# A change to a kernel

A Trainium2 kernel in Tile. Each change is traced through the code before it is run; then its result is given, and at the end why.

## The inputs

From the reference program:

~~~python
kernel_name = 'mk_gnn_preln_d4_gnn_r16_a962d7'
~~~

The reference program's inputs, by name, type and shape:

~~~text
x: float32 [6250, 128]
src: int32 [100000]
dst: int32 [100000]
edge_attr_3: float32 [100000, 3]
L0_gnn_W1: float32 [128, 128]
L0_gnn_b1: float32 [128]
L0_gnn_W2: float32 [128, 128]
L0_gnn_b2: float32 [128]
L2_gnn_W: float32 [128, 128]
L2_gnn_b: float32 [128]
L3_gnn_W1: float32 [131, 128]
L3_gnn_b1: float32 [128]
L3_gnn_W2: float32 [128, 128]
L3_gnn_b2: float32 [128]
L3_gnn_gamma: float32 [128]
L3_gnn_beta: float32 [128]
~~~

## The kernel

This version passes the check below. Parts that the changes do not touch are left out, as marked.

~~~python
from contextlib import ExitStack
import concourse.bass as bass
import concourse.tile as tile
from concourse import mybir
from concourse.masks import make_identity
F32 = mybir.dt.float32
F16 = mybir.dt.float16
I32 = mybir.dt.int32
AF = mybir.ActivationFunctionType
ALU = mybir.AluOpType
AX = mybir.AxisListType
PSUM = bass.MemoryType.PSUM
# ... lines 13 to 16 left out
NC = 49
NP = NC * P
NT = 784
NTR = 782
GT = 16
NG = NT // GT
# ... lines 23 to 27 left out
LAG = 3
# ... lines 29 to 39 left out
SB = 240
# ... lines 41 to 49 left out
AH = 7
ZG = 2 * LAG + 3
EXTRA = 0
PUMP = 1
class Gnn:
# ... lines 55 to 330 left out
        yield
        y = nd.tile([P, P], F32, name="y")
        nc.vector.scalar_tensor_tensor(y, pn, self.rd_dn[:, c:c + 1], self.b2, op0=ALU.mult, op1=ALU.add)
        nc.vector.scalar_tensor_tensor(x, y, 0.0, x, op0=ALU.max, op1=ALU.add)
        self.store_x(3, c, x)
        h = nd.tile([P, P], F32, name="hh")
        yield from self.ln_relu(h, x)
        nc.scalar.dma_start(self.h3[c * P:(c + 1) * P, :], h)
        yield
        pt = self.pn()
        nc.tensor.transpose(pt, h, self.ident)
        yield
        hT = nd.tile([P, P], F32, name="s")
        nc.scalar.copy(hT, pt)
        yield
        pg = self.pn()
        nc.tensor.matmul(pg, hT, self.w31a, start=True, stop=True)
        yield
        gt = nd.tile([P, P], F32, name="v")
        if self.split:
            nc.vector.scalar_tensor_tensor(gt, pg, self.up3, self.b31u, op0=ALU.mult, op1=ALU.add)
            yield
            z = self.zg[:, c, :, :]
            nc.scalar.copy(z[:, 0, :], gt)
            yield
            nc.vector.tensor_sub(z[:, 1, :], gt, z[:, 0, :])
        else:
            nc.vector.tensor_add(gt, pg, self.b31)
        self.store(4, c, gt)
    def fin_mlp(self, c, aT):
        nc, nd = self.nc, self.nd
        x = self.load_x(3, c)
        pn = self.pn()
        nc.tensor.matmul(pn, aT, self.w32, start=True, stop=True)
        s = nd.tile([P, P], F32, name="s")
        h = nd.tile([P, P], F32, name="hh")
        nc.sync.dma_start(h, self.h3[c * P:(c + 1) * P, :])
        nc.vector.tensor_add(s, pn, h)
        y = nd.tile([P, P], F32, name="y")
        nc.vector.scalar_tensor_tensor(y, self.b32, self.deg[:, c:c + 1], s, op0=ALU.mult, op1=ALU.add)
        z = nd.tile([P, P], F32, name="z")
        self.whole(self.layernorm(z, y))
        nc.vector.tensor_mul(z, z, self.gam)
        nc.vector.tensor_add(z, z, self.bet)
        o = nd.tile([P, P], F32, name="o")
        nc.vector.tensor_add(o, z, x)
        nc.scalar.dma_start(self.io["out"][c * P:(c + 1) * P, :], o)
    def fast(self):
        nc, tc, dr = self.nc, self.tc, self.dr
        self.tabs = {k: dr.tile([NP, 2 * P], F16, name=f"tabs{k}") for k in (0, 1, 3)}
        self.amat = [dr.tile([P, NC * SB], F16, name=f"amat{b}") for b in range(XA // SB)]
        with tc.tile_pool(name="node", bufs=NDB) as self.nd, tc.tile_pool(name="zparts", bufs=1) as zp, ExitStack() as ctx:
            xa = zp.tile([P, NC, P], F32, name="xa")
            za = zp.tile([P, NC, 2 * P], F16, name="za")
            zb = [xa[:, c, :].bitcast(F16).rearrange("p (a b) -> p a b", a=2) for c in range(NC)]
            for k, a in enumerate(range(0, NC, 7)):
                (nc.sync if k % 2 else nc.scalar).dma_start(
                    xa[:, a:a + 7, :], self.io["x"][a * P:(a + 7) * P, :].rearrange("(c p) d -> p c d", p=P))
            with tc.tile_pool(name="deg", bufs=1) as dp:
                self.count(dp)
                self.fast_degrees(dp)
                run = self.window_edges(dp)
                mv = self.first_moments(dp, xa)
                self.prep0(dp, mv, xa, za)
                self.window_columns(zp, dp, run)
            za = [za[:, c, :].rearrange("p (a b) -> p a b", a=2) for c in range(NC)]
            self.sum_pools(ctx)
            self.ab, self.blocks = ctx.enter_context(tc.tile_pool(name="amat", bufs=1)).tile([P, 2, NC, SB], F16, name="a"), [None, None]
            self.zp, self.zput = za, zb
            self.windows_and_sum()
            self.route_prep()
            self.mlp_prep()
            self.zp = zb
            self.fast_sum(1, DENSE[1], self.fin_gcn2)
        self.zput = None
        ctx0 = self.ctx.enter_context(ExitStack())
        if True:
            zp = ctx0.enter_context(tc.tile_pool(name="zrows", bufs=1))
            self.zt = zp.tile([P, ZG * GT * P], F32, name="zt")
            k = NC * SB
# ... lines 411 to 417 stand in the diff
                self.sum_pools(ctx)
                for a in range(0, NC, 7):
                    self.nc.sync.dma_start(za[:, a:a + 7, :], self.tabs[3][a * P:(a + 7) * P, :].rearrange("(c p) d -> p c d", p=P))
                self.zp = [za[:, c, :].rearrange("p (a b) -> p a b", a=2) for c in range(NC)]
                self.fast_sum(3, DENSE[2], self.fin_mean)
        self.nd = ctx0.enter_context(tc.tile_pool(name="node", bufs=NDB))
        self.fast_mlp()
        ctx0.close()
    def count(self, tmp):
        nc = self.nc
        HW, B = 14, 112
        lo = tmp.tile([P, NT], I32, name="lo")
        nc.vector.tensor_single_scalar(lo, self.dstT, 15, op=ALU.bitwise_and)
        hi = tmp.tile([P, NT], I32, name="hi")
        nc.vector.tensor_single_scalar(hi, self.dstT, 4, op=ALU.logical_shift_right)
        lof, hif = tmp.tile([P, NT], F16, name="lof"), tmp.tile([P, NT], F16, name="hif")
        nc.vector.tensor_copy(lof, lo)
        hb = tmp.tile([P, NT], I32, name="hb")
        nc.gpsimd.iota(hb, pattern=[[8, NG], [0, GT]], base=-3, channel_multiplier=0)
        nc.vector.tensor_sub(hif, hi, hb)
        num = tmp.tile([P, 16, B], F16, name="num")
        nc.vector.tensor_copy(num, self.iota16[:, :16].unsqueeze(2).to_broadcast([P, 16, B]))
        zero = tmp.tile([P, 512], F16, name="zero")
        nc.gpsimd.memset(zero, 0.0)
        with self.tc.tile_pool(name="psd", bufs=1, space=PSUM) as psd:
            pd = psd.tile([P, 512], F32, name="pd")
            nc.tensor.matmul(pd[:16, :], zero[:, :16], zero, start=True, stop=False, skip_group_check=True)
            for t0 in range(0, NT, B):
                ol = tmp.tile([P, 16, B], F16, name="ol", bufs=3)
                nc.vector.tensor_tensor(ol, lof[:, t0:t0 + B].unsqueeze(1).to_broadcast([P, 16, B]), num, op=ALU.is_equal)
                oh = tmp.tile([P, HW, B], F16, name="ohh", bufs=3)
                nc.vector.tensor_tensor(oh, hif[:, t0:t0 + B].unsqueeze(1).to_broadcast([P, HW, B]), num[:, :HW, :],
                                        op=ALU.is_equal)
                for j in range(B):
                    g = (t0 + j) // GT
                    nc.tensor.matmul(pd[:16, 8 * g:8 * g + HW], ol[:, :, j], oh[:, :, j], start=False,
                                     stop=(t0 + j == NT - 1), skip_group_check=True)
            self.cnt = tmp.tile([16, 8 * NC], F32, name="cnt")
            nc.vector.tensor_copy(self.cnt, pd[:16, 3:3 + 8 * NC])
    def fast_degrees(self, dp):
        nc = self.nc
        sel = dp.tile([16, 240], F32, name="sel")
        nc.gpsimd.memset(sel, 0.0)
        nc.gpsimd.affine_select(out=sel, in_=sel, pattern=[[-1, 240]], compare_op=ALU.not_equal,
                                fill=1.0, base=112, channel_multiplier=1)
        d3 = self.cnt.rearrange("l (c j) -> l c j", j=8)
        pn = self.pn()
        for j in range(8):
            nc.tensor.matmul(pn[:, :NC], sel[:, 112 - 16 * j:240 - 16 * j], d3[:, :, j],
                             start=(j == 0), stop=(j == 7))
        nc.vector.tensor_copy(self.deg, pn[:, :NC])
        self.degrees()
        QW = NW // ST
        pt = self.pn()
        nc.tensor.transpose(pt[:NC, :], self.deg, self.ident)
        dT = dp.tile([NC, P], F32, name="dT")
        nc.vector.tensor_copy(dT, pt[:NC, :])
        dd = self.dr.tile([NC, P], F32, name="degd")
        nc.sync.dma_start(dd, dT)
        dw = dp.tile([ST, QW, WN], F32, name="dw")
        nc.sync.dma_start(dw.rearrange("p k d -> p (k d)"),
                          dd.rearrange("a b -> (a b)")[0:N].rearrange("(p k) -> p k", p=ST))
        cw = dp.tile([ST, QW], F32, name="cw")
        nc.vector.tensor_reduce(cw, dw, axis=AX.X, op=ALU.add)
        cs = dp.tile([ST, QW + 1], F32, name="cs")
        nc.vector.memset(cs[:, 0:1], 0.0)
        for k in range(QW):
            nc.vector.tensor_add(cs[:, k + 1:k + 2], cs[:, k:k + 1], cw[:, k:k + 1])
        before = dp.tile([ST, ST], F32, name="bef")
        nc.gpsimd.memset(before, 1.0)
        nc.gpsimd.affine_select(out=before, in_=before, pattern=[[1, ST]], compare_op=ALU.is_gt,
                                fill=0.0, base=0, channel_multiplier=-1)
        pb = self.pn()
        nc.tensor.matmul(pb[:ST, 0:1], before, cs[:, QW:QW + 1], start=True, stop=True)
        of = dp.tile([ST, QW], F32, name="of")
        nc.vector.tensor_scalar(of, cs[:, :QW], pb[:ST, 0:1], None, op0=ALU.add)
        self.woff = self.cp.tile([ST, QW], I32, name="woff")
        nc.vector.tensor_copy(self.woff, of)
    def window_edges(self, wt):
        QW = NW // ST
# ... lines 498 to 531 left out
    def windows_and_sum(self):
        with self.tc.tile_pool(name="psw", bufs=2, space=PSUM) as self.psw, \
                self.tc.tile_pool(name="woh", bufs=3) as self.wop:
# ... lines 535 to 571 left out
    def load_counts(self, b, i, end=None):
        for h in [end] if end else range(AH, NC + 1, AH):
            self.nc.sync.dma_start(self.ab[:, i, h - AH:h, :].rearrange("p h d -> p (h d)"), self.amat[b][:, (h - AH) * SB:h * SB])
    def sum_pools(self, ctx):
        tc = self.tc
        def pool(name, bufs, **kw):
            return ctx.enter_context(tc.tile_pool(name=name, bufs=bufs, **kw))
# ... lines 579 to 581 left out
    def fast_sum(self, k, X, fin, make=False):
        nc, tc, acc = self.nc, self.tc, self.acc
        ab, rp, op, psa = self.ab, self.rows_p, self.oh_p, self.psa
        with ExitStack() as ctx2:
            ctx2.enter_context(tc.manual_schedule(engines={mybir.EngineType.Pool}))
            state, done, full, live = {"rest": X}, set(), set(), []
            def advance():
                for c in range(NC):
                    s, e = c * P, (c + 1) * P
                    if c not in done and all(b in full for b in range(s // SB, -(-min(e, X) // SB))) and (e <= X or e <= state["rest"]):
                        live.append(fin(c, acc[:, s:e]))
                        done.add(c)
            def pump():
                for f in list(live):
# ... lines 596 to 604 left out
            def dense(b, k2, later):
# ... lines 606 to 609 left out
                for h in range(NC):
# ... lines 611 to 613 left out
                    if later is not None and h % AH == AH - 1:
                        self.load_counts(later, k2, h + 1)
# ... lines 616 to 625 left out
            def gathered():
                upto = X
                for g in range(max(0, (X - 177) // P), NG):
# ... lines 629 to 649 left out
                    state["rest"] = NP if g == NG - 1 else P * g + 80
                    advance()
            it = gathered()
            blocks = self.blocks
            order = [b for b in blocks if b is not None and b * SB < X]
            order += [b for b in range(X // SB) if b not in blocks]
# ... lines 656 to 660 left out
            first = blocks.index(order[0]) if order[0] in blocks else 0
            slot = [(first + n) % 2 for n in range(len(order))]
            def place(n):
                b, i = order[n], slot[n]
                there = blocks[i] == b
                blocks[i] = b
# ... lines 667 to 672 left out
            else:
                for n in range(2):
                    if not place(n):
                        self.load_counts(order[n], slot[n])
# ... lines 677 to 702 left out
    def mlp_prep(self):
# ... lines 704 to 710 left out
        def parts(pool, v, shape, put):
# ... lines 712 to 717 left out
        with self.tc.tile_pool(name="parts", bufs=3) as pool:
            w = pool.tile([3, P], F32, name="wf")
            nc.vector.tensor_scalar(w, self.w31b, self.up3[:3, :], None, op0=ALU.mult)
            parts(pool, w, [3, P], lambda i, h: nc.sync.dma_start(w3[i], h))
            Q = NT // 4
            for a in range(0, NT, Q):
# ... lines 724 to 727 left out
                parts(pool, v, [P, 3, Q], lambda i, h: nc.sync.dma_start(row(self.at3[i]), h))
# ... lines 729 to 731 left out
    def fast_mlp(self):
        nc, tc = self.nc, self.tc
        BF, I16 = mybir.dt.bfloat16, mybir.dt.int16
        with ExitStack() as ctx:
            def pool(name, bufs, **kw):
                return ctx.enter_context(tc.tile_pool(name=name, bufs=bufs, **kw))
# ... lines 738 to 795 left out
            def close(G):
# ... lines 797 to 806 left out
                for c in [g - 1] * (g > 0) + [g] * (g == NG - 1):
# ... lines 808 to 817 left out
            for g in range(NG):
                nxt = load(g + 1) if g + 1 < NG else None
# ... lines 820 to 866 left out
    def route_prep(self):
# ... lines 868 to 884 left out
        with self.tc.tile_pool(name="flat", bufs=1) as fp:
# ... lines 886 to 904 left out
    def fast_route(self):
# ... lines 906 to 908 left out
        with ExitStack() as ctx:
# ... lines 910 to 922 left out
            zs, ohs, slots, made = {}, {}, {}, set()
            def load():
                for t in range(NT):
                    g, j = divmod(t, GT)
                    if j == 0:
                        k = (g - NG) % ZG * GT * P
                        zs[g] = self.zt[:, k:k + GT * P].rearrange("p (j d) -> p j d", j=GT)
                    self.gather(zs[g][:, j, :], self.tab[2], t)
# ... lines 931 to 941 left out
            def rows(g):
# ... lines 943 to 950 left out
                if g + 1 < NG:
# ... lines 952 to 954 left out
                if made[k] is None:
                    made[k] = self.slot_rows(zp, g, k)
            class Item:
                def __init__(self, s, g):
                    self.s, self.g = s, g
            def own_load(it):
                if it.g + 2 < NC:
                    it.xc = rp.tile([P, P], F32, name="xc", bufs=4)
                    nc.sync.dma_start(it.xc, self.xt[it.g + 2])
            def u_load(it):
                it.uw = rp.tile([P, GT // 4, 2, P], F16, name="uw")
                for q in range(GT // 4):
                    r0 = P * it.g + 32 * q
                    nc.sync.dma_start(it.uw[:, q, :, :].rearrange("p a b -> p (a b)"), uts[it.s][r0:r0 + P, :])
                it.pe, it.ms = {}, {}
                own_load(it)
            def u_rows(it, q):
                pe = it.pe[q] = pse.tile([P, 4, P], F32, name="pe")
                for i in range(4):
                    j = q * 4 + i
                    for k in range(2):
                        nc.tensor.matmul(pe[:, i, :], ohs[it.g][:, j * P:(j + 1) * P], it.uw[:, q, k, :],
                                         start=(k == 0), stop=(k == 1))
            def product(it, q):
                if q == 0:
                    it.pr = rp.tile([P, DC, PT * CAPS], F32, name="pr")
                if q * 4 < PT:
                    n = 4 * CAPS
                    o = it.pr[:, :, q * n:q * n + n].rearrange("p d n -> p n d")
                else:
                    if q * 4 == PT:
                        it.pd = rp.tile([P, (GT - PT) * CAPS, DC], F32, name="pd")
                    o = it.pd[:, (q * 4 - PT) * CAPS:(q * 4 - PT + 4) * CAPS, :]
                nc.vector.tensor_mul(o, zs[it.g][:, q * 4:q * 4 + 4, :].rearrange("p j (c d) -> p (j c) d", d=DC),
                                     it.pe[q].rearrange("p j (c d) -> p (j c) d", d=DC))
            def logits_pe(it, h):
                if h == 0:
                    it.lp = self.pn()[:, :PT * CAPS]
                for d in range(DC // 2 * h, DC // 2 * (h + 1)):
                    nc.tensor.matmul(it.lp, self.ident, it.pr[:, d, :], start=(d == 0), stop=(d == DC - 1))
            def exponentials(it):
                it.ex = rp.tile([P, GT, CAPS], F32, name="ex")
                ex = it.ex.rearrange("p j c -> p (j c)")
                nc.scalar.activation(ex[:, :PT * CAPS], it.lp, AF.Exp, scale=1.0 / USC)
            def logits_rest(it):
                it.lg = rp.tile([P, (GT - PT) * CAPS], F32, name="lg")
                nc.vector.tensor_reduce(it.lg, it.pd, axis=AX.X, op=ALU.add)
            def exponentials_rest(it):
                ex = it.ex.rearrange("p j c -> p (j c)")
                nc.scalar.activation(ex[:, PT * CAPS:], it.lg, AF.Exp, scale=1.0 / USC)
            def softmax_a(it):
                it.sm = rp.tile([P, GT], F32, name="sm")
                nc.vector.tensor_reduce(it.sm, it.ex, axis=AX.X, op=ALU.add)
            def softmax_b(it):
                nc.vector.reciprocal(it.sm, it.sm)
            def softmax_c(it):
                it.pw = rp.tile([P, GT, CAPS], F32, name="pw")
                nc.vector.tensor_mul(it.pw, it.ex, it.sm.unsqueeze(2).to_broadcast([P, GT, CAPS]))
            def messages(it, q, on_pool):
                at = it.g + it.s * LAG
                pool = POOLT[0 if at < 2 * LAG else 1 if at < NG else 2][q]
                z, pw, k = zs[it.g], it.pw, q * 8
                if q not in it.ms:
                    it.ms[q] = rp.tile([P, 8, P], F32, name="ms")
                e, a, b = (nc.gpsimd, 8 - pool, 8) if on_pool else (nc.vector, 0, 8 - pool)
                if a < b:
                    e.tensor_mul(it.ms[q][:, a:b, :].rearrange("p j (c d) -> p (j c) d", d=DC),
                                 z[:, k + a:k + b, :].rearrange("p j (c d) -> p (j c) d", d=DC),
                                 pw[:, k + a:k + b, :].rearrange("p j c -> p (j c)").unsqueeze(2)
                                 .to_broadcast([P, (b - a) * CAPS, DC]))
            def scatter(it, q):
                if q == 0:
                    it.pl = psl.tile([P, GT // 4, P], F32, name="pl")
                for i in range(8):
                    self.to_slots(it.pl, q * 8 + i, it.ms[q][:, i, :], slots[it.g][0])
            def slots_out(it):
                it.sl = rp.tile([P, GT // 4, P], F32, name="sl", bufs=1)
                nc.scalar.copy(it.sl, it.pl)
            def collect(it, h):
                g, ring = it.g, rings[it.s]
# ... lines 1035 to 1043 stand in the diff
                pass
            def fin_a(it, c):
                f = Fin()
                f.s, f.c = it.s, c
                if f.s == 2:
                    f.x = rp.tile([P, P], F32, name="x", bufs=3)
                    nc.sync.dma_start(f.x, self.xd[1][c * P:(c + 1) * P, :])
                r = rings[it.s][:, c % 3 * P:c % 3 * P + P]
                a, sq = rp.tile([P, P], F32, name="ac"), rp.tile([P, P], F32, name="aq", bufs=1)
                nc.scalar.copy(a, r)
                nc.scalar.activation(sq, r, AF.Square)
                if c + 3 < NC:
                    nc.scalar.copy(r, it.xc)
                f.a, f.sq = a, sq
                return f
            def fin_t(f, pn):
                f.pn = pn
                nc.tensor.transpose(f.pn[:, :P], f.a, self.ident)
                nc.tensor.matmul(f.pn[:, P:P + CAPS], f.sq, self.capsel, start=True, stop=True)
            def fin_b(f):
                sc = USC if f.s < 2 else 1.0
                f.nr = rp.tile([P, CAPS], F32, name="nr")
                nc.scalar.activation(f.nr, f.pn[:, P:P + CAPS], AF.Sqrt, scale=1.0 / sc ** 2)
            def fin_c(f):
                sc = USC if f.s < 2 else 1.0
                f.rn = rp.tile([P, CAPS], F32, name="rn")
                nc.vector.tensor_scalar(f.rn, f.nr, 1e-12 / sc, None, op0=ALU.max)
            def fin_c2(f):
                nc.vector.reciprocal(f.rn, f.rn)
            def fin_c3(f):
                f.u = rp.tile([P, P], F32, name="us")
                nc.vector.tensor_mul(f.u.rearrange("p (c d) -> p c d", d=DC), f.pn[:, :P].rearrange("p (c d) -> p c d", d=DC),
                                     f.rn.unsqueeze(2).to_broadcast([P, CAPS, DC]))
                if f.s < 2:
                    f.b = rp.tile([P, 2, P], F16, name="ub")
                    nc.scalar.copy(f.b[:, 0, :], f.u)
            def fin_d(f):
                c = f.c
                if f.s < 2:
                    nc.vector.tensor_sub(f.b[:, 1, :], f.u, f.b[:, 0, :])
                    nc.sync.dma_start(uts[f.s + 1][PAD + c * P:PAD + (c + 1) * P, :], f.b.rearrange("p a b -> p (a b)"))
                    made.add((f.s, c))
                else:
                    nc.vector.tensor_add(f.x, f.x, f.u)
                    nc.sync.dma_start(self.xd[2][c * P:(c + 1) * P, :], f.x)
                    st = rp.tile([P, 6], F32, name="st")
                    nc.vector.bn_stats(st, f.x)
                    f.mv = rp.tile([P, 2], F32, name="mv", bufs=4)
                    nc.vector.bn_aggr(f.mv, st)
            def fin_e(f):
                f.sd = rp.tile([P, 1], F32, name="sd")
                nc.scalar.activation(f.sd, f.mv[:, 1:2], AF.Sqrt, bias=self.epst, scale=TSC ** -2)
            def fin_f(f):
                f.rs = rp.tile([P, 1], F32, name="rs")
                nc.vector.reciprocal(f.rs, f.sd)
            def fin_f2(f):
                rs, b = f.rs, rp.tile([P, 1], F32, name="lb")
                nc.vector.scalar_tensor_tensor(b, f.mv[:, 0:1], -1.0, rs, op0=ALU.mult, op1=ALU.mult)
                f.h, f.z = rp.tile([P, P], F32, name="hr"), rp.tile([P, 2, P], F16, name="ub")
                for o in (f.h, f.z[:, 0, :]):
                    nc.scalar.activation(o, f.x, AF.Relu, scale=rs, bias=b)
            def fin_g(f):
                nc.vector.tensor_sub(f.z[:, 1, :], f.h, f.z[:, 0, :])
                nc.sync.dma_start(self.tabs[3][f.c * P:(f.c + 1) * P, :], f.z.rearrange("p a b -> p (a b)"))
            def ready(it):
                return it.s == 0 or (it.s - 1, min(it.g + 1, NC - 1)) in made
            items = [Item(s, step - s * LAG) for step in range(NG) for s in range(3) if step >= s * LAG]
            items += [Item(s, g) for s in (1, 2) for g in range(NG - s * LAG, NG)]
            order = {"P": eng.Pool, "V": eng.DVE, "A": eng.Activation, "T": eng.PE, "S": eng.SP}
            ctx.enter_context(tc.manual_schedule(engines={order[e] for e in ORDER}))
            rows_load(0)
            made_rows = rows(0)
            for _ in made_rows:
                pass
            slot_rows(0, 0)
            slot_rows(0, 1)
            u_load(items[0])
# ... lines 1121 to 1126 stand in the diff
                    upto = GT * (I.g + I.s * LAG + 1) + GT * (I.s + 2) / 3
                nxt = items[n + 1] if n + 1 < len(items) else None
                early = nxt and ready(nxt)
                if I and I.s == 0 and I.g + 1 < NG:
                    made_rows = rows(I.g + 1)
                fins = []
                for op in SLOT.split():
                    o, k = op[0], int(op[1:] or 0)
                    if o == "C" and K:
                        collect(K, k)
                    elif o == "l" and early:
                        u_load(nxt)
                    elif o == "p" and I:
                        product(I, k)
                    elif o == "u" and I:
                        u_rows(I, k)
                    elif o == "v" and nxt:
                        if nxt.s == 0:
                            for _ in made_rows:
                                pass
                        if early:
                            u_rows(nxt, k)
                    elif o == "a" and K:
                        fins = [fin_a(K, c) for c in chunks(K)]
                    elif o == "t" and fins:
                        pn = self.pn(4)
                        for i, f in enumerate(fins):
                            fin_t(f, pn[:, 2 * P * i:])
                    elif o == "b":
                        for f in fins:
                            fin_b(f)
                    elif o == "e":
                        for f in L:
                            fin_e(f)
                    elif o == "s" and J:
                        (softmax_a, softmax_b, softmax_c)[k](J)
                    elif o in "mM" and J:
                        messages(J, k, o == "M")
                    elif o == "S" and J:
                        scatter(J, k)
                    elif o == "R" and I:
                        logits_pe(I, k)
                    elif o == "x" and I:
                        exponentials(I)
                    elif o == "r" and I:
                        logits_rest(I)
                    elif o == "X" and I:
                        exponentials_rest(I)
                    elif o == "c":
                        for f in fins:
                            (fin_c, fin_c2, fin_c3)[k](f)
                    elif o == "d":
                        for f in fins:
                            fin_d(f)
                    elif o == "f":
                        for f in L:
                            (fin_f, fin_f2)[k](f)
                    elif o == "g":
                        for f in L:
                            fin_g(f)
                    elif o == "o" and J:
                        slots_out(J)
                    elif o == "w":
                        next(made_rows, None)
                    elif o == "W" and nxt and nxt.s == 0:
                        slot_rows(nxt.g, k)
                    elif o == "G":
                        feed(upto - k)
                if nxt and not early:
                    if ready(nxt):
                        u_load(nxt)
                        u_rows(nxt, 0)
                        u_rows(nxt, 1)
                    else:
                        nxt = None
                if nxt or n + 1 >= len(items):
                    n += 1
                    if nxt and nxt.s == 0:
# ... lines 1205 to 1210 stand in the diff
        with tc.tile_pool(name="sl", bufs=2) as sp, tc.tile_pool(name="sl1", bufs=1) as s1, \
                tc.tile_pool(name="sps", bufs=2, space=PSUM) as ps:
            agg = self.dr.tile([NP + P, P], F32, name="agg")
            utab = self.dr.tile([NP, P], F32, name="utab")
            zero = s1.tile([P, P], F32, name="szero")
            nc.vector.memset(zero, 0.0)
            ti = s1.tile([P, 1], I32, name="sti")
            nc.gpsimd.iota(ti, pattern=[[1, 1]], base=TRASH, channel_multiplier=1)
            trash = s1.tile([P, 1], F32, name="strash")
            nc.vector.tensor_copy(trash, ti)
            low = s1.tile([ST, ST], F32, name="slow")
            nc.gpsimd.memset(low, 1.0)
            nc.gpsimd.affine_select(out=low, in_=low, pattern=[[-1, ST]], compare_op=ALU.is_gt,
                                    fill=0.0, base=0, channel_multiplier=1)
            def edges(make):
                nc.sync.dma_start(agg.rearrange("(k p) d -> p k d", p=P),
                                  zero.unsqueeze(1).to_broadcast([P, NC + 1, P]))
                with tc.For_i(0, E // ST, 1) as t:
                    si = sp.tile([ST, 1], I32, name="si")
                    nc.sync.dma_start(si, self.io["srcE"][bass.ds(t * ST, ST), :])
                    di = sp.tile([ST, 1], I32, name="di")
                    nc.sync.dma_start(di, self.io["dstE"][bass.ds(t * ST, ST), :])
                    dr_ = sp.tile([ST, ST], I32, name="drw")
                    nc.scalar.dma_start(dr_, self.io["dstE"][bass.ds(t * ST, ST), :].rearrange("a b -> b a").to_broadcast([ST, ST]))
                    df = sp.tile([ST, 1], F32, name="df")
                    nc.vector.tensor_copy(df, di)
                    drf = sp.tile([ST, ST], F32, name="drf")
                    nc.vector.tensor_copy(drf, dr_)
                    x = make(t, si, di)
                    same = sp.tile([ST, ST], F32, name="same")
                    nc.vector.tensor_scalar(same, drf, df, None, op0=ALU.is_equal)
                    pm = ps.tile([P, P], F32, name="pm")
                    nc.tensor.matmul(pm[:ST, :], same, x, start=True, stop=True)
                    xs = sp.tile([ST, P], F32, name="xs")
                    nc.vector.tensor_copy(xs, pm[:ST, :])
                    before = sp.tile([ST, ST], F32, name="before")
                    nc.vector.tensor_mul(before, same, low)
                    cnt = sp.tile([ST, 1], F32, name="cnt")
                    nc.vector.tensor_reduce(cnt, before, axis=AX.X, op=ALU.add)
                    nc.vector.tensor_scalar(cnt, cnt, 0.5, None, op0=ALU.is_lt)
                    ix = sp.tile([ST, 1], F32, name="ixf")
                    nc.vector.tensor_sub(ix, df, trash[:ST])
                    nc.vector.tensor_mul(ix, ix, cnt)
                    nc.vector.tensor_add(ix, ix, trash[:ST])
                    ii = sp.tile([ST, 1], I32, name="ixi")
                    nc.vector.tensor_copy(ii, ix)
                    nc.gpsimd.indirect_dma_start(out=agg, out_offset=bass.IndirectOffsetOnAxis(ap=ii[:, 0:1], axis=0),
                                                 in_=xs, in_offset=None, compute_op=ALU.add)
            def rows(table, ix, name):
                r = sp.tile([ST, P], F32, name=name)
                nc.gpsimd.indirect_dma_start(out=r, out_offset=None, in_=table,
                                             in_offset=bass.IndirectOffsetOnAxis(ap=ix[:, 0:1], axis=0))
                return r
            def chunk(c, own=None):
                a = sp.tile([P, P], F32, name="sa")
                nc.sync.dma_start(a, agg[c * P:(c + 1) * P, :])
                pt = ps.tile([P, P], F32, name="pm")
                nc.tensor.matmul(pt, a, self.ident, start=True, stop=own is None)
                if own is not None:
                    nc.tensor.matmul(pt, own, self.ident, start=False, stop=True)
                aT = sp.tile([P, P], F32, name="saT")
                nc.vector.tensor_copy(aT, pt)
                return aT
            self.h = [s1.tile([P, P], F32, name=f"sh{c}") for c in range(NC)]
            self.first_h()
            edges(lambda t, si, di: self.ones[:ST, :])
            for c in range(NC):
                a = sp.tile([P, P], F32, name="sa")
                nc.sync.dma_start(a, agg[c * P:(c + 1) * P, :])
                nc.vector.tensor_copy(self.deg[:, c:c + 1], a[:, 0:1])
            self.degrees()
            for c in range(NC):
                self.prep0_slow(c)
            for k, fin in ((0, self.fin_gcn1), (1, self.fin_gcn2)):
                edges(lambda t, si, di: rows(self.tab[k], si, "sr"))
                for c in range(NC):
                    own = sp.tile([P, P], F32, name="sown")
                    nc.sync.dma_start(own, self.tab[k][c * P:(c + 1) * P, :])
                    self.whole(fin(c, chunk(c, own)))
            for c in range(NC):
# ... lines 1291 to 1338 left out
    def build(self):
# ... lines 1340 to 1343 left out
        with tc.tile_pool(name="tmp", bufs=1) as self.tmp:
# ... lines 1345 to 1349 left out
        with br.Else():
            self.split = False
            with tc.tile_pool(name="node", bufs=2) as self.nd:
# ... lines 1353 to 1398 left out
~~~

## The check

Each version is built for the chip and then run in the instruction-level simulator with its race detector on. The run must end, and the outputs must be finite and agree with the reference within bounds. A version can fail by a data race, a semaphore race, a deadlock, NaN or inf, wrong values, a read of memory that it has not written, or a refusal by the build. The simulator fills memory that was never written with NaN and refuses most reads of bytes that still belong to an earlier tile. Tile gives a tile its slot at its first write; tiles of one tag take their slots in the order in which the code first writes them, while other ready work may be reordered; a deadlock over slots is found when the kernel is built.

## Change 1, to the kernel above

~~~diff
--- before.py
+++ after.py
@@ -411,7 +411,7 @@
             self.ab = self.zt[:, :k].bitcast(F16).rearrange("p (i h d) -> p i h d", i=2, h=NC)
             za = self.zt[:, k:k + NC * P].bitcast(F16).rearrange("p (c d) -> p c d", c=NC)
             self.fast_route()
-            self.blocks = [0, 1]
+            self.blocks = [0, None]
             self.zg = ctx0.enter_context(tc.tile_pool(name="zg", bufs=1)).tile([P, NC, 2, P], F16, name="zg")
             with ExitStack() as ctx:
                 self.nd = ctx.enter_context(tc.tile_pool(name="node", bufs=NDB))
@@ -1035,9 +1035,6 @@
                 self.from_slots(ring, g, it.sl, slots[g][1], h)
                 if it.s == 2 and h:
                     del zs[g], ohs[g], slots[g]
-                    for i in range(2):
-                        if g == NG - ZG + 3 * i + 2:
-                            self.load_counts(i, i)
             def chunks(it):
                 return [it.g - 1] * (it.g > 0) + [it.g] * (it.g == NG - 1)
             class Fin:
@@ -1121,6 +1118,7 @@
             u_rows(items[0], 0)
             u_rows(items[0], 1)
             feed(GT)
+            early_rows = list(range(AH, NC + 1, AH))
             I, J, K, L, n, upto = items[0], None, None, [], 0, GT
             while I or J or K or L:
                 if I:
@@ -1205,6 +1203,8 @@
                         slot_rows(nxt.g, 0)
                         slot_rows(nxt.g, 1)
                 L = [f for f in fins if f.s == 2]
+                if K and early_rows and NG - ZG + 2 not in zs:
+                    self.load_counts(0, 0, early_rows.pop(0))
                 I, J, K = nxt, I, J
     def slow(self):
         nc, tc = self.nc, self.tc
~~~

### Trace

1. Hunks in order.
   - Hunk 1: `self.blocks = [0, None]` says that only half 0 of `self.ab` is already filled.
   - Hunk 2: removes from `collect` the two full loads, block 0 after group 42 (49-9+2) and block 1 after group 45.
   - Hunk 3: adds `early_rows = [7, 14, ..., 49]`, seven entries.
   - Hunk 4: at the end of each loop trip, with `K` set and `42 not in zs`, issues `self.load_counts(0, 0, early_rows.pop(0))`, a sync DMA from `amat[0]` into `self.ab`, which aliases `zt`.

2. Layout of `zt`: 9*16*128 = 18432 floats per partition, 2048 per group. `self.ab` takes floats 0..11760, with half 0 at 0..5880 and half 1 at 5880..11760. One piece is 7*240 F16 = 840 floats. Groups use `k = (g - NG) % ZG * GT * P`: group 40 starts at 0, 41 at 2048, 42 at 4096 (ends at 6144), 43 at 6144. Half 0 therefore lies under groups 40, 41 and 42. It also lies under earlier users of the same slots: group 4 gives (4-49)%9 = 0, group 5 gives 1, group 6 gives 2.

3. Hunk 1 with half 1: could block 1 be assumed loaded? `order` begins with 0, then `order += [b for b in range(X // SB) if b not in blocks]` includes 1. `place(1)` compares `blocks[1] == 1` with `None`, so `there` is false. The branch bodies at 667 to 672 are left out, but the printed `else` loads what is not there. Half 1 raises no fault from the printed lines.

4. Does the new condition mean that group 42 is finished? `zs[g]` is created inside `load()` when `j == 0`, and deleted by `del zs[g], ohs[g], slots[g]`. So `42 not in zs` is true after the deletion, but also before group 42 has ever been gathered. At the start `zs, ohs, slots, made = {}, {}, {}, set()`, and `feed(GT)` concerns the first group. Nothing in the condition excludes the early period.

5. First trips. Start: I=(0,0), J=K=None. Trip 0 ends with K None; trip 1 also, then K becomes item (0,0). Trip 2 has K set, `early_rows` full and 42 absent, so piece 7 goes to floats 0..840. Here I=(0,2) and `upto` = 48+10.7, under 64, so group 4 has not begun and its later gathers overwrite this piece.

6. Following trips with K. Piece 14 goes to floats 840..1680 and piece 21 to 1680..2520. With I=(0,3), `upto` is 74.7; with I=(1,0) it is 64+16 = 80. The body of `feed` and its `k` are left out, so the exact row count is open, but a piece can land on gathered rows of group 4 before item (0,4) reads them through `zs[it.g]`. Those would be count bytes read as F32: small finite numbers, so a wrong routing result.

7. Middle and end. Seven trips with K use up the list while the work is in the first several groups, far below 42. The list is then empty: `early_rows and ...` is false for the rest, including the time after `del zs[42]`. No load follows the last use of groups 40 to 42. Their gathers rewrite floats 0..6144 completely, so none of block 0 survives.

8. Who reads that? After `fast_route`, `self.blocks = [0, None]` gives `there = blocks[i] == b` true for block 0, and the `else` branch skips its `load_counts`. `fast_sum(3, ...)` then takes half 0 as F16 counts while it holds F32 feature rows of groups 40 to 42. The low half of each nonzero float is nearly arbitrary mantissa bits. An F16 exponent of all ones comes up about once in 32 such halves, so among 5880 floats on 128 partitions NaN and inf patterns are practically certain. In a matmul they enter the PSUM sums and the means.

9. Ordering of the new DMA: does it race? It writes the tracked tile `zt` through a view of it. Tile orders overlapping accesses from program order with semaphores, and its DMAs get completion waits. The Trainium skill's DMA page requires such waits, since queue order gives no completion order. The misplaced write is thus an ordered write at the wrong program point. A wait cycle is not visible either: dependencies point back to earlier instructions.

10. Bounds and rules: `h - AH:h` stays in 0..49, dtypes are F16 on both sides, and the bytes of `zt` have been written, by the gathers. No build refusal or uninitialised read shows.

11. Weighing: two value faults. Possible corruption of groups 4 to 6 is finite and comes earlier, but the check meets it only at the output. The stale half 0 is certain on every schedule and puts F16 NaN/inf patterns into the dense sum. The forecast is NaN or inf, with finite wrong values as the runner-up.

Verdict before the run: it produces NaN or inf (chance of passing: 3 in 100).

### Result

The version produced NaN or inf.

~~~text
NonfiniteError: zt_15042 has 232 nan elements, 0.7552083333333334%
~~~

## Trying a fix

Steps 4, 7 and 8 found this fault. In the message, `zt_15042` is `zt`, and 232 NaN elements at 0.7552% make 30720 elements, 128 partitions times `SB` = 240: one row of half 0, never loaded with counts after group 42's last use.

~~~diff
--- before.py
+++ after.py
@@ -1204,5 +1204,5 @@
                         slot_rows(nxt.g, 1)
                 L = [f for f in fins if f.s == 2]
-                if K and early_rows and NG - ZG + 2 not in zs:
+                if K and K.g >= NG - ZG + 2 and early_rows and NG - ZG + 2 not in zs:
                     self.load_counts(0, 0, early_rows.pop(0))
                 I, J, K = nxt, I, J
~~~

`K.g` first reaches 42 at item (0,42), whose rows are then in `zs`, so the test opens only after their deletion at (2,42). Ten items pass through `K` from there: (2,42), (1,46) to (1,48) and (2,43) to (2,48), enough for seven pieces. Groups 43 to 48 start at float 6144, beyond half 0's end at 5880. The main risk is the left-out part of `fast_sum`. Chance of passing: 90 in 100.

The patched version passed the check.

The pass confirms that the added test `K.g >= NG - ZG + 2` cures the fault; the patched version was not run on a chip. Seven pieces fit in the ten remaining items, and the plan of the change is kept: half 0 is loaded in seven pieces before `fast_sum`, and half 1 is left to `fast_sum`. The cause's "one row of half 0" is an inference, since the message names only `zt`.

## Why change 1 failed

The deciding rule is in the code: "absent" is not "finished". A key is missing from `zs` before `load()` enters it as well as after `del zs[g]`. The lines were protected before the change because both loads stood in `collect`, right after that deletion, at `g == NG - ZG + 3 * i + 2`. A chip would use the same overwritten bytes (not run).

The trace in hindsight. Steps 4, 7 and 8 decided it and hold. Step 6 is incomplete: with `upto` at 74.67, piece 14 (floats 840 to 1680) can already meet rows 6 to 10 of group 4. Step 8 followed the NaN into PSUM sums, while the message names `zt` itself. The patched version keeps `[0, None]` and passes, which settles the doubt about half 1. The early pieces over groups 4 to 6 are gone from the patched version too; no run shows whether they did harm. Step 9's freedom from a race or wait cycle was inferred; the pass bears it out for the patched placement only.

To carry over. When a load into reused memory moves behind a "key not in dictionary" test, check whether the key is also absent before its first insertion, and evaluate the test on the first trip that can reach it.
